# A change to a kernel

A Trainium2 kernel in raw Bass. Each change is traced through the code before it is run; then its result is given, and at the end why.

## The inputs

From the reference program:

~~~python
kernel_name = 'mk_sandwich_d2_jaxref_r8_7dfe58'
~~~

The reference program's inputs, by name, type and shape:

~~~text
L0_attn_hidden_states: float32 [1, 1024, 512]
L0_attn_Wq: float32 [512, 512]
L0_attn_Wk: float32 [128, 512]
L0_attn_Wv: float32 [128, 512]
L0_attn_Wo: float32 [512, 512]
L0_ffn_gate_w: int32 [512, 1792]
L0_ffn_gate_z: int32 [4, 1792]
L0_ffn_gate_s: float32 [4, 1792]
L0_ffn_up_w: int32 [512, 1792]
L0_ffn_up_z: int32 [4, 1792]
L0_ffn_up_s: float32 [4, 1792]
L0_ffn_down_w: int32 [1792, 512]
L0_ffn_down_z: int32 [14, 512]
L0_ffn_down_s: float32 [14, 512]
L1_attn_in_proj_w: float32 [18560, 512]
L1_attn_conv_w: float32 [10240, 1, 4]
L1_attn_conv_b: float32 [10240]
L1_attn_dt_bias: float32 [128]
L1_attn_A_log: float32 [128]
L1_attn_D: float32 [128]
L1_attn_norm_w: float32 [8192]
L1_attn_out_proj_w: float32 [512, 8192]
L1_ffn_W_gate: float32 [1376, 512]
L1_ffn_W_up: float32 [1376, 512]
L1_ffn_W_down: float32 [512, 1376]
~~~

## The kernel

This version passes the check below. Parts that the changes do not touch are left out, as marked.

~~~python
from contextlib import ExitStack
import numpy as np
import concourse.bass as bass
from concourse import mybir
F32 = mybir.dt.float32
I32 = mybir.dt.int32
ALU = mybir.AluOpType
ACT = mybir.ActivationFunctionType
AX = mybir.AxisListType
BF16 = mybir.dt.bfloat16
P = 128
S = 1024
D = 512
NT = S // P
KD = D // P
HALF = 512
NH, NKV, HD = 32, 8, 16
REP = NH // NKV
TOPK = 128
ROUNDS = TOPK // 8
# ... lines 21 to 29 stand in the diff
FORCE = 0
KEYS = [(TILE_ORDER[u // REP] + 1) * P for u in range(UNITS)]
SC_AT = [sum(KEYS[:u]) for u in range(UNITS)]
EPS = 1e-5
LOW = -1.0e30
MH, MP, MN, MG = 128, 64, 128, 8
INTER = MH * MP
GC = INTER // MG
GH = MH // MG
CT = GC // P
TAPS = 4
NORMS = 4
def build_program(nc, a, out):
    ctx = ExitStack()
    def sem(name):
        return ctx.enter_context(nc.semaphore(name))
    def psum(name, shape):
        return ctx.enter_context(nc.psum_tensor(name, shape, F32))
    def allocator(stack):
        def sb(name, shape, dt=F32):
            return stack.enter_context(nc.sbuf_tensor(name, shape, dt))
        return sb
    sb = allocator(ctx)
    pA, pB, pC, pD = (psum(n, [P, 2 * HALF]) for n in ("pA", "pB", "pC", "pD"))
    x_res = sb("x_res", [P, NT, D])
    xT = sb("xT", [P, KD, S])
    y_acc = sb("y_acc", [P, NT, D])
    ident = sb("ident", [P, P])
    tri_le = sb("tri_le", [P, P])
    tri_gt = sb("tri_gt", [P, P])
    ones = sb("ones", [P, P])
    stats = sb("stats", [P, NT, 6])
    mean_var = sb("mean_var", [P, NT, 2])
    var_eps = sb("var_eps", [P, NT])
    std = sb("std", [P, NT])
    rstd = sb("rstd", [P, NT])
    with ExitStack() as st:
        s_ = allocator(st)
        cosT = s_("cosT", [P, S])
        sinT = s_("sinT", [P, S])
        w_qk = s_("w_qk", [P, 4, KD, P])
        w_o = s_("w_o", [P, KD, D])
        qT = s_("qT", [P, S])
        kT = s_("kT", [P, S])
        v_all = s_("v_all", [P, NT, NKV, HD + 1])
# ... lines 75 to 83 stand in the diff
        future_h = s_("future_h", [P, P], BF16)
        tabs = s_("tabs", [P, 5, SELECTING])
        st6 = s_("st6", [P, SELECTING, 6])
        mean, sd, slope, neg_thr, thr, tmp = (s_(n, [P, SELECTING])
                                              for n in ("mean", "sd", "slope", "neg_thr", "thr", "tmp"))
        cur, lo, hi, gap = (s_(n, [P, SELECTING, 2]) for n in ("cur", "lo", "hi", "gap"))
        m_up, m_down = (s_(n, [P, SELECTING], I32) for n in ("m_up", "m_down"))
        cand = s_("cand", [P, SELECTING, 9])
        hot, hot2 = (s_(n, [P, SELECTING, 8]) for n in ("hot", "hot2"))
        iota8 = s_("iota8", [P, 8])
        good_n = s_("good_n", [1, 16], I32)
        good_min = s_("good_min", [1, 1], I32)
        top8 = s_("top8", [P, 8])
        row_max = s_("row_max", [P, UNITS])
        neg_max = s_("neg_max", [P, UNITS])
        inv_sum = s_("inv_sum", [P, REP])
    with ExitStack() as st:
        s_ = allocator(st)
        q_gu_i = s_("q_gu_i", [P, 2, 2, KD, P], I32)
        q_gu_z = s_("q_gu_z", [P, 2, 2, KD, P], I32)
        q_gu_s = s_("q_gu_s", [P, 2, 2, KD, P])
        q_d_i = s_("q_d_i", [P, 2, D], I32)
        q_d_z = s_("q_d_z", [P, 2, D], I32)
# ... lines 107 to 109 left out
        ff_gate = s_("ff_gate", [P, S])
        ff_h = s_("ff_h", [P, 2, S])
    with ExitStack() as st:
        s_ = allocator(st)
# ... lines 114 to 128 left out
        conv_in = s_("conv_in", [P, 2, TAPS - 1 + S])
        conv_out = s_("conv_out", [P, 2, S])
        bT = s_("bT", [P, S])
        cT = s_("cT", [P, S])
# ... lines 133 to 163 left out
    exp_ready = sem("exp_ready")
    probs_ready = sem("probs_ready")
    probs_turned = sem("probs_turned")
# ... lines 167 to 175 left out
    def dve_linker(dve):
        count = [0]
        def link(ins):
            count[0] += 1
            ins.then_inc(dve_step, 1)
            dve.wait_ge(dve_step, count[0])
# ... lines 182 to 209 left out
    def pe_turn_x(pe, n):
        for t in range(NT):
# ... lines 212 to 215 left out
            for k in range(KD):
                last = nc.tensor.transpose(dst[:, k * P:(k + 1) * P], y_acc[:, t, k * P:(k + 1) * P], ident[:, :])
# ... lines 218 to 225 left out
    def credit(eng, s, n):
        eng.sem_inc(s, n)
# ... lines 228 to 233 left out
    var_ln = [sem("var_known_a"), sem("var_known_b")]
    sd_ready = [sem("sd_ready_a"), sem("sd_ready_b")]
    sd_step = sem("sd_step")
    thr_ready = [sem("thr_ready_a"), sem("thr_ready_b")]
    act_counted = sem("act_counted")
    dve_counted = sem("dve_counted")
    pick_step = sem("pick_step")
    below_masked = sem("below_masked")
    below_ready = sem("below_ready")
    best_taken = sem("best_taken")
    good_summed = sem("good_summed")
    good_total = sem("good_total")
    good_read = sem("good_read")
    strike_step = sem("strike_step")
    chosen = sem("chosen")
    keep_ready = sem("keep_ready")
    def unit(u):
        return TILE_ORDER[u // REP], u % REP
    def keys(u):
        return (unit(u)[0] + 1) * P
    def scores_of(u):
        return sc[:, SC_AT[u]:SC_AT[u] + keys(u)]
# ... lines 256 to 262 stand in the diff
        sp.dma_start(x_res[:, :, :], a["x"]).then_inc(x_loaded, 16)
        for dst, src in ((ident, "ident"), (tri_le, "tri_le"), (tri_gt, "tri_gt"), (ones, "ones"),
                         (cosT, "cosT"), (sinT, "sinT")):
            sp.dma_start(dst[:, :], a[src]).then_inc(const_loaded, 16)
        sp.dma_start(tabs[:, :, :], a["tabs"]).then_inc(const_loaded, 16)
        sp.dma_start(w_v[:, :, :], a["w_v"]).then_inc(const_loaded, 16)
        sp.dma_start(w_o[:, :, :], a["w_o"]).then_inc(const_loaded, 16)
        with sp.Fori(0, NKV) as g:
            sp.wait_ge(qk_used, g + 1)
            sp.dma_start(w_qk[:, :], a["w_qk"][bass.ds(g, 1)].rearrange("a p m k c -> (a p) m k c"))\
                .then_inc(wqk_loaded, 16)
    def attn_pe(pe):
        pe.wait_ge(const_loaded, CONSTS)
        pe_turn_x(pe, 0)
        pe.wait_ge(xT_ready, NT)
        for t in range(NT):
            if t >= 2:
                pe.wait_ge(v_copied, t - 1)
            dst = pB[:, (t % 2) * HALF:(t % 2) * HALF + P]
            for k in range(KD):
                last = nc.tensor.matmul(dst, xT[:, k, t * P:(t + 1) * P], w_v[:, k, :],
                                        start=(k == 0), stop=(k == KD - 1))
            last.then_inc(v_ready, 1)
        pe.wait_ge(v_copied, NT)
        with pe.Fori(0, NKV) as g:
            pe.wait_ge(wqk_loaded, 16 * (g + 1))
            pe.wait_ge(good_read, 2 * g + 1)
            for m in range(4):
                ps = (pA, pB)[m % 2]
                if m < 2:
                    pe.wait_ge(scores_used, g * UNITS + 2)
# ... lines 294 to 302 left out
            pe.wait_ge(masks_ready, 2)
            for u in range(UNITS):
                t, h = unit(u)
                if u < 2:
                    pe.wait_ge(rope_used, 4 * g + 3 + u)
                else:
                    pe.wait_ge(scores_used, g * UNITS + u + 1)
                ps = (pA, pB)[u % 2]
                n = keys(u)
                for c in range(0, n, HALF):
                    e = min(n, c + HALF)
                    nc.tensor.matmul(ps[:, c:e], qT[HD * 2 * h:HD * 2 * (h + 1), t * P:(t + 1) * P],
                                     kT[HD * 2 * h:HD * 2 * (h + 1), c:e], start=True, stop=(e < n))
                nc.tensor.matmul(ps[:, n - P:n], ident_h[:, :], future_h[:, :], start=False, stop=True)\
                    .then_inc(scores_ready, 1)
            def flag(b):
                pe.wait_ge(good_summed, 2 * g + b + 1)
                pe.wait_ge(good_read, 2 * g + b + 1)
                lo_, hi_, _ = BATCHES[b]
                nc.tensor.matmul(pA[0:1, 0:hi_ - lo_], ones[:, 0:1], tmp[:, lo_ - REP:hi_ - REP],
                                 start=True, stop=True).then_inc(good_total, 1)
            def turn(u):
# ... lines 325 to 334 stand in the diff
                nk = keys(u) // P
                pe.wait_ge(probsT_ready, g * UNITS + u + 2)
                if h == 0:
                    pe.wait_ge(heads_used, g * NT + j + 1)
                at = (j % 2) * HALF + h * (HD + 1)
                for k in range(nk):
                    last = nc.tensor.matmul(pD[:, at:at + HD + 1], pT[:, u % 2, k, :],
                                            v_grp[:, k, :], start=(k == 0), stop=(k == nk - 1))
                last.then_inc(heads_ready, 1)
            for u in range(UNITS):
                if u == BATCHES[0][0]:
                    flag(0)
                if u == FLAG_B_AT:
                    flag(1)
                turn(u)
                if u >= 1:
                    weigh(u - 1)
            weigh(UNITS - 1)
        pe.wait_ge(heads_used, NKV * NT + 2)
        for t in range(NT):
            if t >= 2:
                pe.wait_ge(ao_ready, t - 1)
            dst = pA[:, (t % 2) * HALF:(t % 2 + 1) * HALF]
            for k in range(KD):
                last = nc.tensor.transpose(dst[:, k * P:(k + 1) * P], y_acc[:, t, k * P:(k + 1) * P], ident[:, :])
            last.then_inc(ao_turned, 1)
        for t in range(NT):
            pe.wait_ge(ao_ready, t + 1)
            if t >= 2:
                pe.wait_ge(wo_copied, t - 1)
            dst = pB[:, (t % 2) * HALF:(t % 2 + 1) * HALF]
            for k in range(KD):
                last = nc.tensor.matmul(dst, xT[:, k, t * P:(t + 1) * P], w_o[:, k, :],
                                        start=(k == 0), stop=(k == KD - 1))
            last.then_inc(wo_done, 1)
    def attn_act(act):
# ... lines 371 to 377 left out
        credit(act, exp_ready, UNITS)
        credit(act, act_counted, 2)
        credit(act, probsT_ready, 1)
        with act.Fori(0, NKV) as g:
            def deviation(b):
                lo, hi, _ = BATCHES[b]
                s = slice(lo - REP, hi - REP)
                act.wait_ge(var_ln[b], g + 1)
                nc.scalar.activation(sd[:, s], sd[:, s], ACT.Ln).then_inc(sd_step, 1)
                act.wait_ge(sd_step, 2 * g + b + 1)
                nc.scalar.activation(sd[:, s], sd[:, s], ACT.Exp, scale=0.5).then_inc(sd_ready[b], 1)
            def count(b, i):
                lo, _, mid = BATCHES[b]
                act.wait_ge(thr_ready[b], g * SEARCH + i + 1)
                done = g * SEARCH * sum(N_ACT) + counts_before(N_ACT, b, i)
                for u in range(lo, mid):
                    act.wait_ge(act_counted, done + u - lo + 1)
                    nc.scalar.activation(junk[:, (u - lo + counts_before(N_ACT, b, i)) % 2, 0:keys(u)], scores_of(u),
                                         ACT.Sign, bias=neg_thr[:, u - REP:u - REP + 1],
                                         accum_out=cur[:, u - REP, 1:2]).then_inc(act_counted, 1)
            def exponentials(u):
                if u < REP:
# ... lines 400 to 408 stand in the diff
                if u >= 2:
                    act.wait_ge(heads_ready, g * UNITS + u - 1)
                n = keys(u)
# ... lines 412 to 428 stand in the diff
            nc.scalar.activation(xT[:, :, t * P:(t + 1) * P], src, ACT.Copy).then_inc(ao_ready, 1)
        for t in range(NT):
            act.wait_ge(wo_done, t + 1)
            nc.scalar.activation(y_acc[:, t, :], pB[:, (t % 2) * HALF:(t % 2 + 1) * HALF], ACT.Copy).then_inc(wo_copied, 1)
        act_std(act, 1)
        act_std(act, 2)
    def attn_pool(pool):
        with pool.Fori(0, NKV) as g:
            def lower(u):
# ... lines 438 to 457 stand in the diff
        dve_norm_into(dve, link, 0, 0)
        dve.wait_ge(v_copied, NT)
        dve.wait_ge(const_loaded, CONSTS)
        nc.vector.tensor_copy(ident_h[:, :], ident[:, :]).then_inc(masks_ready, 1)
        link(nc.vector.tensor_tensor(zb[:, 0, 0:P], tri_le[:, :], ident[:, :], ALU.subtract))
        nc.vector.tensor_scalar(future_h[:, :], zb[:, 0, 0:P], LOW, None, ALU.mult).then_inc(masks_ready, 1)
        for k in range(8):
# ... lines 465 to 475 stand in the diff
            def step(ins):
                steps[0] += 1
                ins.then_inc(pick_step, 1)
                dve.wait_ge(pick_step, g * PICK_STEPS + steps[0])
            nc.vector.tensor_copy(v_grp[:, :, :], v_all[:, :, bass.ds(g, 1), :].rearrange("p t a d -> p (t a) d"))
            for m, dst in ((0, qT), (1, kT)):
                dve.wait_ge(rope_q, 4 * g + 2 * m + 1)
                nc.vector.tensor_tensor(zb[:, 0, :], pA[:, :], cosT[:, :], ALU.mult).then_inc(rope_used, 1)
                dve.wait_ge(rope_q, 4 * g + 2 * m + 2)
                nc.vector.tensor_tensor(zb[:, 1, :], pB[:, :], sinT[:, :], ALU.mult).then_inc(rope_used, 1)
                dve.wait_ge(rope_used, 4 * g + 2 * m + 2)
                nc.vector.tensor_tensor(dst[:, :], zb[:, 0, :], zb[:, 1, :], ALU.add).then_inc(qkT_ready, 1)
                dve.wait_ge(qkT_ready, 2 * g + m + 1)
            dve.sem_inc(qk_used, 1)
            def take(u):
                dve.wait_ge(scores_ready, g * UNITS + u + 1)
                dve.wait_ge(exp_ready, g * UNITS + u + 1)
                nc.vector.tensor_scalar(scores_of(u), (pA, pB)[u % 2][:, 0:keys(u)], 1.0, None, ALU.mult, ALU.max,
                                        accum_out=row_max[:, u:u + 1]).then_inc(scores_used, 1)
            def sample(u):
                dve.wait_ge(scores_used, g * UNITS + u + 3)
                return nc.vector.bn_stats(st6[:, u - REP, :], scores_of(u)[:, 0:min(SAMPLE, keys(u) - P)])
            def variance(b):
                lo, hi, _ = BATCHES[b]
                s = slice(lo - REP, hi - REP)
                nc.vector.tensor_tensor(mean[:, s], st6[:, s, 1], st6[:, s, 4], ALU.add)
                step(nc.vector.tensor_tensor(sd[:, s], st6[:, s, 2], st6[:, s, 5], ALU.add))
                nc.vector.tensor_scalar(mean[:, s], mean[:, s], 0.5, None, ALU.mult)
                nc.vector.scalar_tensor_tensor(out=sd[:, s], in0=sd[:, s], scalar=1e-20, in1=inv_n[:, s],
                                               op0=ALU.max, op1=ALU.mult).then_inc(var_ln[b], 1)
            def first_thresholds(b):
                lo_, hi_, _ = BATCHES[b]
                s = slice(lo_ - REP, hi_ - REP)
                dve.wait_ge(sd_ready[b], g + 1)
                nc.vector.tensor_tensor(slope[:, s], it[:, s], sd[:, s], ALU.mult)
                step(nc.vector.tensor_tensor(tmp[:, s], zt[:, s], sd[:, s], ALU.mult))
                step(nc.vector.tensor_tensor(cur[:, s, 0], tmp[:, s], mean[:, s], ALU.add))
                nc.vector.tensor_scalar(neg_thr[:, s], cur[:, s, 0], -1.0, None, ALU.mult).then_inc(thr_ready[b], 1)
                nc.vector.scalar_tensor_tensor(out=lo[:, s, 0], in0=sd[:, s], scalar=-6.0, in1=mean[:, s],
                                               op0=ALU.mult, op1=ALU.add)
                nc.vector.scalar_tensor_tensor(out=hi[:, s, 0], in0=sd[:, s], scalar=6.0, in1=mean[:, s],
                                               op0=ALU.mult, op1=ALU.add)
                nc.vector.tensor_copy(lo[:, s, 1], n_seen[:, s])
                step(nc.vector.memset(hi[:, s, 1], 0.0))
            def count(b, i):
                _, hi_, mid = BATCHES[b]
                before = counts_before(N_DVE, b, i)
# ... lines 523 to 529 stand in the diff
                lo_, hi_, mid = BATCHES[b]
                s, s_act = slice(lo_ - REP, hi_ - REP), slice(lo_ - REP, mid - REP)
# ... lines 532 to 538 stand in the diff
                step(nc.vector.tensor_scalar(m_down[:, s], cur[:, s, 1], AIM, None, ALU.is_lt))
                apart(dve)
                nc.vector.copy_predicated(lo[:, s, :], wide(m_up), cur[:, s, :])
                step(nc.vector.copy_predicated(hi[:, s, :], wide(m_down), cur[:, s, :]))
                if i == 0:
                    step(nc.vector.scalar_tensor_tensor(out=tmp[:, s], in0=cur[:, s, 1], scalar=AIM, in1=slope[:, s],
                                                        op0=ALU.subtract, op1=ALU.mult))
                    step(nc.vector.tensor_tensor(cur[:, s, 0], cur[:, s, 0], tmp[:, s], ALU.add))
                elif i < SEARCH - 1:
                    step(nc.vector.tensor_tensor(gap[:, s, :], hi[:, s, :], lo[:, s, :], ALU.subtract))
                    step(nc.vector.reciprocal(tmp[:, s], gap[:, s, 1]))
                    step(nc.vector.scalar_tensor_tensor(out=tmp[:, s], in0=lo[:, s, 1], scalar=AIM, in1=tmp[:, s],
                                                        op0=ALU.subtract, op1=ALU.mult))
                    step(nc.vector.tensor_tensor(tmp[:, s], tmp[:, s], gap[:, s, 0], ALU.mult))
                    step(nc.vector.tensor_tensor(cur[:, s, 0], lo[:, s, 0], tmp[:, s], ALU.subtract))
                else:
                    nc.vector.tensor_copy(cur[:, s, :], hi[:, s, :])
                    step(nc.vector.tensor_scalar(m_up[:, s], lo[:, s, 1], TOPK + 0.25, None, ALU.is_lt))
                    apart(dve)
                    step(nc.vector.copy_predicated(cur[:, s, :], wide(m_up), lo[:, s, :]))
                    step(nc.vector.tensor_copy(cand[:, s, 0], cur[:, s, 0]))
                if i < SEARCH - 1:
                    nc.vector.tensor_scalar(neg_thr[:, s], cur[:, s, 0], -1.0, None, ALU.mult)\
                        .then_inc(thr_ready[b], 1)
            def mask_below(u):
                dve.wait_ge(best_taken, g * SELECTING + u - REP + 1)
                nc.vector.tensor_scalar(zb[:, (u - REP) % 3, 0:keys(u)], scores_of(u), cur[:, u - REP, 0:1], LOW,
                                        ALU.is_ge, ALU.mult).then_inc(below_masked, 1)
            def best_below(u):
                dve.wait_ge(below_ready, g * SELECTING + u - REP + 1)
                apart(dve)
                nc.vector.max(cand[:, u - REP, 1:9], zb[:, (u - REP) % 3, 0:keys(u)]).then_inc(best_taken, 1)
            def strike_out(u):
                s_u, w_u, m_u = scores_of(u), zb[:, 0, 0:keys(u)], zb[:, 1, 0:keys(u)]
# ... lines 573 to 585 left out
                nc.vector.memset(thr[:, u - REP:u - REP + 1], LOW / 8)
# ... lines 587 to 590 left out
            def choose(b):
                lo_, hi_, _ = BATCHES[b]
                n = hi_ - lo_
                s = slice(lo_ - REP, hi_ - REP)
                dve.wait_ge(best_taken, g * SELECTING + hi_ - REP + 3)
                wide = lambda x: x[:, s].rearrange("p (u a) -> p u a", a=1).to_broadcast([P, n, 8])
                eight = iota8[:, :].rearrange("p (a k) -> p a k", a=1).to_broadcast([P, n, 8])
                step(nc.vector.tensor_scalar(tmp[:, s], cur[:, s, 1], -1.0, float(TOPK), ALU.mult, ALU.add))
                step(nc.vector.tensor_tensor(hot[:, s, :], eight, wide(tmp), ALU.is_equal))
                nc.vector.tensor_tensor(hot2[:, s, :], hot[:, s, :], cand[:, s, 1:9], ALU.mult)
                step(nc.vector.tensor_tensor(hot[:, s, :], hot[:, s, :], cand[:, s, 0:8], ALU.mult))
                nc.vector.tensor_reduce(tmp[:, s], hot2[:, s, :], AX.X, ALU.add)
                step(nc.vector.tensor_reduce(thr[:, s], hot[:, s, :], AX.X, ALU.add))
                nc.vector.tensor_tensor(tmp[:, s], tmp[:, s], thr[:, s], ALU.is_lt).then_inc(good_summed, 1)
                dve.wait_ge(good_total, 2 * g + b + 1)
                nc.vector.tensor_copy(good_n[0:1, 0:n], pA[0:1, 0:n]).then_inc(good_read, 1)
                dve.wait_ge(good_read, 2 * g + b + 2)
                step(nc.vector.tensor_reduce(good_min[0:1, 0:1], good_n[0:1, 0:n], AX.X, ALU.min))
                apart(dve)
                least = nc.vector.value_load(good_min[0:1, 0:1], min_val=0, max_val=P)
                with dve.If(least < P + FORCE):
                    for u in range(lo_, hi_):
                        found = nc.vector.value_load(good_n[0:1, u - lo_:u - lo_ + 1], min_val=0, max_val=P)
                        with dve.If(found < P + FORCE):
                            strike_out(u)
# ... lines 616 to 625 stand in the diff
                at = (j % 2) * HALF
                o = pD[:, at:at + REP * (HD + 1)].rearrange("p (h d) -> p h d", h=REP)
                nc.vector.reciprocal(inv_sum[:, :], o[:, :, HD]).then_inc(inv_ready, 1)
                dve.wait_ge(inv_ready, g * NT + j + 1)
                dst = y_acc[:, t, bass.ds(g * (REP * HD), REP * HD)].rearrange("p (h d) -> p h d", h=REP)
                nc.vector.tensor_tensor(dst, o[:, :, 0:HD],
                                        inv_sum[:, :].rearrange("p (h a) -> p h a", a=1).to_broadcast([P, REP, HD]),
                                        ALU.mult).then_inc(heads_used, 1)
# ... lines 634 to 665 stand in the diff
            for i in range(a1 - a0):
                u = b0 + i
                if u < b1:
# ... lines 669 to 681 stand in the diff
            assert steps[0] == PICK_STEPS, steps[0]
        dve.wait_ge(wo_copied, NT)
        dve_residual(dve, link, 1)
    def ffn_plan(name, nf, quant, w_gu_src, w_d_src, norm):
        names = ("gu_raw_used", "d_raw_used", "gu_ready", "d_ready", "gu_used",
                 "d_used", "gate_ready", "silu_ready", "up_ready", "h_ready", "down_ready", "added", "dq_step")
        sems = {s: sem(f"{name}_{s}") for s in names}
        for s in ("gu_loaded", "d_loaded"):
            sems[s] = [sem(f"{name}_{s}_{p}") for p in ("even", "odd")]
        return dict(sems, nf=nf, quant=quant, gu=w_gu_src, d=w_d_src, norm=norm, pairs=(nf - 1) // 2)
    def ffn_steps(eng, f, step, first, tail):
        first()
        with eng.Fori(0, f["pairs"]) as j:
            for p in range(2):
                step(2 * j + 1 + p, (1 + p) % 2, j + p)
        for it in range(2 * f["pairs"] + 1, f["nf"]):
            tail(it, it % 2, it // 2)
    def ffn_loads(sp, f):
        gu_free = f["gu_raw_used"] if f["quant"] else f["gu_used"]
        d_free = f["d_raw_used"] if f["quant"] else f["d_used"]
        def load(it, par, nth):
            sp.wait_ge(gu_free, it + 1)
# ... lines 704 to 723 left out
    def ffn_pe(pe, f):
# ... lines 725 to 739 left out
        def down(it, par, nth):
# ... lines 741 to 745 left out
            for t in range(NT):
                pe.wait_ge(f["added"], it * NT + t + 1)
                ps = (pC, pD)[t // 2 % 2][:, (t % 2) * HALF:(t % 2 + 1) * HALF]
                nc.tensor.matmul(ps, ff_h[:, par, t * P:(t + 1) * P], w_d[:, par, :], start=True, stop=True)\
                    .then_inc(f["down_ready"], 1)
        def step(it, par, nth):
            gate_up(it, par, nth)
            down(it - 1, 1 - par, nth - 1 + par)
        ffn_steps(pe, f, step, lambda: gate_up(0, 0, 0), step)
        down(f["nf"] - 1, (f["nf"] - 1) % 2, (f["nf"] - 1) // 2)
    def ffn_act(act, f):
        act_copy_xT(act, f["norm"])
        credit(act, f["silu_ready"], 1)
# ... lines 759 to 763 left out
    def ffn_dve(dve, f, link):
        dve.wait_ge(xn_turned, (f["norm"] + 1) * NT)
        link(nc.vector.memset(y_acc[:, :, :], 0.0))
        credit(dve, f["h_ready"], 1)
        credit(dve, f["added"], 4)
        credit(dve, f["gu_used"], 2)
        credit(dve, f["d_used"], 2)
        if f["quant"]:
            credit(dve, f["gu_raw_used"], 2)
            credit(dve, f["d_raw_used"], 2)
# ... lines 774 to 800 left out
        def add_down(it, par):
            for t in range(NT):
                dve.wait_ge(f["down_ready"], it * NT + t + 1)
                ps = (pC, pD)[t // 2 % 2][:, (t % 2) * HALF:(t % 2 + 1) * HALF]
# ... lines 805 to 812 left out
        def step(it, par, nth):
            hidden(it, par)
            unpack_gu(it + 1, 1 - par, nth + par)
            add_down(it - 1, 1 - par)
            unpack_d(it + 1, 1 - par, nth + par)
# ... lines 818 to 820 left out
        ffn_steps(dve, f, step if f["quant"] else tail, first, tail)
# ... lines 822 to 864 left out
    def mamba_pe(pe):
# ... lines 866 to 874 left out
        for ps, tri in ((pB, tri_le), (pC, tri_gt), (pD, ones)):
# ... lines 876 to 880 left out
        credit(pe, m["quad_done"], 2)
        credit(pe, m["decay_raw"], 2)
        with pe.Fori(0, MG) as g:
# ... lines 884 to 892 left out
            def turn_hs(c):
                ps = (pB, pC)[c % 2]
                pe.wait_ge(m["silu_ready"], g * NC + c + 2)
                pe.wait_ge(m["hs_copied"], g * CT + c + 1)
                for z in range(NT):
                    last = nc.tensor.transpose(ps[:, z * P:(z + 1) * P], conv_out[:, c % 2, z * P:(z + 1) * P], ident[:, :])
# ... lines 899 to 913 left out
            def turn_g(z):
# ... lines 915 to 919 left out
                for c in range(CT):
                    last = nc.tensor.transpose(pC[:, c * P:(c + 1) * P], y_tok[:, c * P:(c + 1) * P], ident[:, :])
# ... lines 922 to 931 left out
            for z in range(NT):
# ... lines 933 to 944 left out
                nc.tensor.transpose(pD[:, P:2 * P], bT[:, tok], ident[:, :]).then_inc(m["cb_raw"], 1)
# ... lines 946 to 968 left out
                if z:
                    turn_g(z - 1)
                    pe.wait_ge(m["gT_ready"], g * NT + z + 1)
                    for half in range(2):
                        last = nc.tensor.matmul(pC[:, half * HALF:(half + 1) * HALF], cT[:, tok],
# ... lines 974 to 976 left out
                if z < NT - 1:
# ... lines 978 to 981 left out
                    for half in range(2):
                        last = nc.tensor.matmul(pC[:, half * HALF:(half + 1) * HALF], b_tok[:, :],
# ... lines 984 to 987 left out
    def mamba_act(act):
# ... lines 989 to 993 left out
        nc.scalar.activation(x_dt[:, :], x_dt[:, :], ACT.Exp, scale=-1.0).then_inc(m["dt_act"], 1)
        nc.scalar.activation(a_neg[:, :], a_neg[:, :], ACT.Exp).then_inc(m["dt_act"], 1)
# ... lines 996 to 998 left out
        for dst, ps in ((e_start, pB), (e_end, pC), (e_chunk, pD)):
            nc.scalar.activation(dst[:, :, :].rearrange("p t h -> p (t h)"), ps[:, :], ACT.Exp)\
                .then_inc(m["decays_ready"], 1)
        credit(act, m["hbc_used"], 2)
        credit(act, m["gate_w_used"], 1)
        credit(act, m["proj_copied"], 2)
        credit(act, m["silu_ready"], 1)
        credit(act, m["hs_copied"], 2)
        credit(act, m["gate_silu"], 1)
        credit(act, m["gT_ready"], 1)
        credit(act, m["decay_ready"], 2)
        with act.Fori(0, MG) as g:
# ... lines 1011 to 1017 left out
            def copy_hs(c):
                act.wait_ge(m["turned"], g * CT + c + 1)
                nc.scalar.activation(hs[:, :, c * P:(c + 1) * P], (pB, pC)[c % 2][:, :].rearrange("p (z c) -> p z c", c=P),
# ... lines 1021 to 1034 left out
            def group_norm(z):
# ... lines 1036 to 1042 left out
                nc.scalar.activation(grp_rstd[:, :], ln_v[:, :], ACT.Exp, scale=-0.5).then_inc(m["rstd_ready"], 1)
            def copy_gT(z):
# ... lines 1045 to 1047 left out
                nc.scalar.activation(gT[:, :, :].rearrange("p c t -> p (c t)"), pC[:, :], ACT.Copy)\
                    .then_inc(m["gT_ready"], 1)
            for z in range(NT):
# ... lines 1051 to 1062 left out
                for j in range(NQ):
# ... lines 1064 to 1067 left out
                    nc.scalar.activation(decay[:, j % 2].rearrange("p h l -> p (h l)"), ps, ACT.Exp)\
# ... lines 1069 to 1073 left out
    def mamba_pool(pool):
        pool.wait_ge(m["dtA_ready"], 1)
        pool.wait_ge(m["dt_step"], 5)
        credit(pool, m["skip_ready"], 1)
# ... lines 1078 to 1108 left out
    def mamba_dve(dve, link):
# ... lines 1110 to 1131 left out
        credit(dve, m["conv_w_used"], 1)
        credit(dve, m["bc_used"], 1)
        credit(dve, m["out_w_used"], 1)
        credit(dve, m["conv_ready"], 2)
        credit(dve, m["g_ready"], 1)
        credit(dve, m["y_read"], 1)
        credit(dve, m["out_added"], 1)
        with dve.Fori(0, MG) as g:
            dve.wait_ge(m["conv_w_loaded"], 16 * (g + 1))
            for c in range(NC):
# ... lines 1142 to 1148 left out
                nc.vector.tensor_scalar(o, conv_in[:, c % 2, TAPS - 1:TAPS - 1 + S], w_conv[:, c, TAPS - 1:TAPS],
                                        w_conv[:, c, TAPS:TAPS + 1], ALU.mult, ALU.add).then_inc(m["conv_step"], 1)
                for k in range(TAPS - 2, -1, -1):
                    dve.wait_ge(m["conv_step"], own + TAPS - 1 - k)
                    ins = nc.vector.scalar_tensor_tensor(out=o, in0=conv_in[:, c % 2, k:k + S],
# ... lines 1154 to 1162 left out
            def variance(z):
                dve.wait_ge(m["sq_ready"], g * NT + z + 1)
                nc.vector.tensor_scalar(ssq[:, :], ssq[:, :], 1.0 / GC, EPS, ALU.mult, ALU.add).then_inc(m["v_ready"], 1)
# ... lines 1166 to 1173 left out
            for z in range(NT):
                dve.wait_ge(m["cb_raw"], g * NT + z + 1)
                nc.vector.tensor_tensor(cb[:, :], pD[:, 0:P], tri_le[:, :], ALU.mult).then_inc(m["cb_ready"], 1)
                if z:
                    variance(z - 1)
# ... lines 1179 to 1186 left out
                if z:
# ... lines 1188 to 1190 left out
                    nc.vector.tensor_tensor(by_head(y_off[:, :]), by_head(pC[:, :]), bcast(heads(e_start, z, g), MP),
# ... lines 1192 to 1204 left out
                if z < NT - 1:
                    if z:
# ... lines 1207 to 1210 left out
                        nc.vector.tensor_tensor(state[:, :], pC[:, :], state[:, :], ALU.add).then_inc(m["state_ready"], 1)
                    else:
                        dve.wait_ge(m["state_raw"], g * (NT - 1) + z + 1)
                        nc.vector.tensor_copy(state[:, :], pC[:, :]).then_inc(m["state_ready"], 1)
                else:
                    dve.sem_inc(m["y_step"], 1)
            variance(NT - 1)
# ... lines 1218 to 1221 left out
    def _(sp):
# ... lines 1223 to 1232 left out
    def _(pe):
# ... lines 1234 to 1238 left out
    def _(act):
# ... lines 1240 to 1249 left out
    def _(pool):
# ... lines 1251 to 1253 left out
    def _(dve):
# ... lines 1255 to 1267 left out
def rope_constants():
    inv = (1.0 / np.float32(10000.0) ** (np.arange(0, HD, 2, dtype=np.float32) / HD)).astype(np.float32)
    freqs = np.outer(np.arange(S, dtype=np.float32), inv).astype(np.float32)
    emb = np.concatenate([freqs, freqs], axis=-1)
    sign = np.where(np.arange(HD) < HD // 2, -1.0, 1.0).astype(np.float32)
    cos, sin = np.zeros((2, P, S), np.float32)
# ... lines 1274 to 1277 left out
def search_tables():
# ... lines 1279 to 1281 left out
    tabs = np.zeros((P, 5, SELECTING), np.float32)
    for i in range(SELECTING):
# ... lines 1284 to 1289 left out
def lay_out(x, wq, wk, wv, wo, gate_w, gate_z, gate_s, up_w, up_z, up_s, down_w, down_z, down_s,
# ... lines 1291 to 1294 left out
    arrays = {
        "x": x.reshape(NT, P, D).transpose(1, 0, 2),
        "ident": np.eye(P, dtype=np.float32), "ones": np.ones((P, P), np.float32),
# ... lines 1298 to 1350 left out
def kernel(**inputs):
# ... lines 1352 to 1357 left out
    out = nc.dram_tensor("out_dram", (S, D), F32, kind="ExternalOutput").ap()
    build_program(nc, aps, out.rearrange("(t p) d -> p t d", p=P))
    r = _run(nc, [{n + "_dram": w for n, w in arrays.items()}], core_ids=[0])
    return r.results[0]["out_dram"].reshape(1, S, D)
~~~

## The check

Each version is built for the chip and then run in the instruction-level simulator with its race detector on. The run must end, and the outputs must be finite and agree with the reference within bounds. A version can fail by a data race, a semaphore race, a deadlock, NaN or inf, wrong values, a read of memory that it has not written, or a refusal by the build. The simulator fills memory that was never written with NaN and refuses most reads of bytes that still belong to an earlier tile.

## Change 1, to the kernel above

~~~diff
--- before.py
+++ after.py
@@ -21,9 +21,15 @@
 UNITS = NT * REP
 SELECTING = UNITS - REP
 TILE_ORDER = [0, 7, 5, 2, 1, 6, 4, 3]
-BATCHES = ((4, 20, 15), (20, 32, 29))
+BATCHES = ((4, 20, 12), (20, 32, 27))
 FLAG_B_AT = 17
 SEARCH = 5
+EARLY = 3
+PER_ROUND = 4
+COUNT_ORDER = [(0, i) for i in range(EARLY)] + [(b, i + (EARLY if b == 0 else 0)) for i in range(SEARCH)
+                                                for b in (1, 0) if b or i + EARLY < SEARCH]
+LATE_EVERY = 5
+EXPS = 3
 AIM = 124.5
 SAMPLE = 256
 PICK_STEPS = 90
@@ -75,9 +81,9 @@
         v_grp = s_("v_grp", [P, NT, HD + 1])
         sc = s_("sc", [P, sum(KEYS)])
         zb = s_("zb", [P, 3, S])
-        kb = s_("kb", [P, 2, S])
+        dve_junk = s_("dve_junk", [P, 2, S], BF16)
         junk = s_("junk", [P, 2, S], BF16)
-        ex = s_("ex", [P, 2, S])
+        ex = s_("ex", [P, EXPS, S])
         w_v = ex[:, 0, 0:KD * P].rearrange("p (k c) -> p k c", k=KD)
         pT = s_("pT", [P, 2, NT, P])
         ident_h = s_("ident_h", [P, P], BF16)
@@ -256,7 +262,7 @@
     N_ACT = [mid - lo for lo, _, mid in BATCHES]
     N_DVE = [hi - mid for _, hi, mid in BATCHES]
     def counts_before(n, b, i):
-        return i * sum(n) + (n[0] if b else 0)
+        return sum(n[b_] for b_, _ in COUNT_ORDER[:COUNT_ORDER.index((b, i))])
     def batch_of(u):
         return 0 if u < BATCHES[1][0] else 1
     def attn_loads(sp):
@@ -325,10 +331,10 @@
                 if u < REP:
                     pe.wait_ge(exp_ready, g * UNITS + UNITS + u + 1)
                 else:
-                    pe.wait_ge(probs_ready, g * SELECTING + u - REP + 3)
+                    pe.wait_ge(probs_ready, g * SELECTING + u - REP + 1)
                 pe.wait_ge(probsT_ready, g * UNITS + u + 1)
                 for k in range(keys(u) // P):
-                    last = nc.tensor.transpose(pC[:, k * P:(k + 1) * P], ex[:, u % 2, k * P:(k + 1) * P], ident[:, :])
+                    last = nc.tensor.transpose(pC[:, k * P:(k + 1) * P], ex[:, u % EXPS, k * P:(k + 1) * P], ident[:, :])
                 last.then_inc(probs_turned, 1)
             def weigh(u):
                 j, h = divmod(u, REP)
@@ -400,9 +406,9 @@
                     act.wait_ge(neg_max_ready, g + 1)
                 elif u == BATCHES[0][0] or u == BATCHES[1][0]:
                     act.wait_ge(chosen, 2 * g + batch_of(u) + 1)
-                if u >= 2:
-                    act.wait_ge(probs_turned, g * UNITS + u - 1)
-                nc.scalar.activation(ex[:, u % 2, 0:keys(u)], scores_of(u), ACT.Exp, bias=neg_max[:, u:u + 1],
+                if u >= EXPS:
+                    act.wait_ge(probs_turned, g * UNITS + u - EXPS + 1)
+                nc.scalar.activation(ex[:, u % EXPS, 0:keys(u)], scores_of(u), ACT.Exp, bias=neg_max[:, u:u + 1],
                                      scale=1.0 / float(np.sqrt(HD))).then_inc(exp_ready, 1)
             def copy_probs(u):
                 act.wait_ge(probs_turned, g * UNITS + u + 1)
@@ -412,17 +418,16 @@
                 nc.scalar.activation(pT[:, u % 2, 0:n // P, :], pC[:, 0:n].rearrange("p (n c) -> p n c", c=P),
                                      ACT.Copy).then_inc(probsT_ready, 1)
             deviation(0)
-            count(0, 0)
-            deviation(1)
-            count(1, 0)
-            for i in range(1, SEARCH):
-                count(0, i)
-                count(1, i)
+            for b, i in COUNT_ORDER:
+                if (b, i) == (1, 0):
+                    deviation(1)
+                count(b, i)
+            for u in range(EXPS - 1):
+                exponentials(u)
             for u in range(UNITS):
-                exponentials(u)
-                if u >= 1:
-                    copy_probs(u - 1)
-            copy_probs(UNITS - 1)
+                if u + EXPS - 1 < UNITS:
+                    exponentials(u + EXPS - 1)
+                copy_probs(u)
         for t in range(NT):
             act.wait_ge(ao_turned, t + 1)
             src = pA[:, (t % 2) * HALF:(t % 2 + 1) * HALF].rearrange("p (k c) -> p k c", k=KD)
@@ -438,20 +443,8 @@
                 z = zb[:, (u - REP) % 3, 0:keys(u)]
                 pool.wait_ge(below_masked, g * SELECTING + u - REP + 1)
                 nc.gpsimd.tensor_tensor(z, scores_of(u), z, ALU.add).then_inc(below_ready, 1)
-            def drop(u):
-                e = ex[:, u % 2, 0:keys(u)]
-                pool.wait_ge(keep_ready, g * SELECTING + u - REP + 1)
-                pool.wait_ge(exp_ready, g * UNITS + UNITS + u + 1)
-                nc.gpsimd.tensor_tensor(e, e, kb[:, u % 2, 0:keys(u)], ALU.mult).then_inc(probs_ready, 1)
-            (a0, a1, _), (b0, b1, _) = BATCHES
-            for u in range(a0, a1):
+            for u in range(REP, UNITS):
                 lower(u)
-            for i in range(a1 - a0):
-                if b0 + i < b1:
-                    lower(b0 + i)
-                drop(a0 + i)
-            for u in range(b0, b1):
-                drop(u)
     def attn_dve(dve, link):
         link(nc.vector.memset(v_all[:, :, :, HD:HD + 1], 1.0))
         dve.wait_ge(x_loaded, 16)
@@ -465,11 +458,10 @@
             link(nc.vector.memset(iota8[:, k:k + 1], float(k)))
         credit(dve, heads_used, 2)
         credit(dve, best_taken, 3)
-        credit(dve, dve_counted, 3)
+        credit(dve, dve_counted, 2)
         credit(dve, qk_used, 1)
         credit(dve, scores_used, 2)
         credit(dve, good_read, 1)
-        credit(dve, probs_ready, 2)
         zt, it, inv_n, half_n, n_seen = (tabs[:, i, :] for i in range(5))
         with dve.Fori(0, NKV) as g:
             steps = [0]
@@ -523,7 +515,7 @@
                 done = g * SEARCH * sum(N_DVE) + before
                 for u in range(mid, hi_):
                     dve.wait_ge(dve_counted, done + u - mid + 1)
-                    nc.vector.tensor_scalar(zb[:, (before + u - mid) % 3, 0:keys(u)], scores_of(u),
+                    nc.vector.tensor_scalar(dve_junk[:, (before + u - mid) % 2, 0:keys(u)], scores_of(u),
                                             cur[:, u - REP, 0:1], None, ALU.is_ge, ALU.add,
                                             accum_out=cur[:, u - REP, 1:2]).then_inc(dve_counted, 1)
             def narrow(b, i):
@@ -532,7 +524,7 @@
                 pair = [P, hi_ - lo_, 2]
                 wide = lambda mask: mask[:, s].rearrange("p (u a) -> p u a", a=1).to_broadcast(pair)
                 dve.wait_ge(act_counted, g * SEARCH * sum(N_ACT) + counts_before(N_ACT, b, i) + N_ACT[b] + 2)
-                dve.wait_ge(dve_counted, g * SEARCH * sum(N_DVE) + counts_before(N_DVE, b, i) + N_DVE[b] + 3)
+                dve.wait_ge(dve_counted, g * SEARCH * sum(N_DVE) + counts_before(N_DVE, b, i) + N_DVE[b] + 2)
                 step(nc.vector.scalar_tensor_tensor(out=cur[:, s_act, 1], in0=cur[:, s_act, 1], scalar=0.5,
                                                     in1=half_n[:, s_act], op0=ALU.mult, op1=ALU.add))
                 nc.vector.tensor_scalar(m_up[:, s], cur[:, s, 1], AIM, None, ALU.is_ge)
@@ -616,10 +608,11 @@
                         with dve.Else():
                             dve.nop()
                 dve.sem_inc(chosen, 1)
-            def keep(u):
-                dve.wait_ge(probs_ready, g * SELECTING + u - REP + 1)
-                nc.vector.tensor_scalar(kb[:, u % 2, 0:keys(u)], scores_of(u), thr[:, u - REP:u - REP + 1], None,
-                                        ALU.is_ge).then_inc(keep_ready, 1)
+            def drop(u):
+                e = ex[:, u % EXPS, 0:keys(u)]
+                dve.wait_ge(exp_ready, g * UNITS + UNITS + u + 1)
+                nc.vector.scalar_tensor_tensor(out=e, in0=scores_of(u), scalar=thr[:, u - REP:u - REP + 1], in1=e,
+                                               op0=ALU.is_ge, op1=ALU.mult).then_inc(probs_ready, 1)
             def finish_tile(j):
                 t = TILE_ORDER[j]
                 dve.wait_ge(heads_ready, g * UNITS + j * REP + REP)
@@ -634,32 +627,41 @@
             (a0, a1, _), (b0, b1, _) = BATCHES
             for u in range(a0):
                 take(u)
-            for b in range(2):
-                for u in range(*BATCHES[b][:2]):
-                    take(u)
-                    if u > BATCHES[b][0]:
-                        sample(u - 1)
-                step(sample(BATCHES[b][1] - 1))
-                if b:
-                    first_thresholds(0)
-                    count(0, 0)
-                variance(b)
+            def search(b, i):
+                if i:
+                    narrow(b, i - 1)
+                else:
+                    first_thresholds(b)
+                count(b, i)
+            for u in range(a0, a1):
+                take(u)
+                if u > a0:
+                    sample(u - 1)
+            step(sample(a1 - 1))
+            variance(0)
+            for u in range(b0, b1):
+                take(u)
+                if u > b0:
+                    sample(u - 1)
+                if (u - b0) % PER_ROUND == 0 and (u - b0) // PER_ROUND < EARLY:
+                    search(0, (u - b0) // PER_ROUND)
+            step(sample(b1 - 1))
+            variance(1)
             nc.vector.tensor_scalar(neg_max[:, :], row_max[:, :], -1.0 / float(np.sqrt(HD)), None, ALU.mult)\
                 .then_inc(neg_max_ready, 1)
-            first_thresholds(1)
-            for i in range(SEARCH):
-                if i:
-                    count(0, i)
-                    narrow(1, i - 1)
-                count(1, i)
-                narrow(0, i)
+            late = COUNT_ORDER[COUNT_ORDER.index((0, SEARCH - 1)) + 2:]
+            for b, i in COUNT_ORDER[EARLY:-len(late)]:
+                search(b, i)
+            narrow(0, SEARCH - 1)
             mask_below(a0)
             mask_below(a0 + 1)
-            narrow(1, SEARCH - 1)
             for u in range(a0, a1):
                 if u + 2 < a1:
                     mask_below(u + 2)
                 best_below(u)
+                if (u - a0 + 1) % LATE_EVERY == 0 and (u - a0 + 1) // LATE_EVERY <= len(late):
+                    search(*late[(u - a0 + 1) // LATE_EVERY - 1])
+            narrow(1, SEARCH - 1)
             choose(0)
             mask_below(b0)
             mask_below(b0 + 1)
@@ -669,13 +671,13 @@
                     if u + 2 < b1:
                         mask_below(u + 2)
                     best_below(u)
-                keep(a0 + i)
+                drop(a0 + i)
                 if i >= 2 and (i - 2) % REP == 0:
                     finish_tile((a0 + i) // REP - 1)
                 if i == FLAG_B_AT - a0 - 1:
                     choose(1)
             for u in range(b0, b1):
-                keep(u)
+                drop(u)
                 if (u - 2) % REP == 0:
                     finish_tile(u // REP - 1)
             finish_tile(NT - 1)
~~~

### Trace

1. Hunks in order.
 - Constants: `BATCHES` midpoints 12 and 27; new `EARLY`, `PER_ROUND`, `COUNT_ORDER`, `LATE_EVERY`, `EXPS = 3`.
 - Buffers: `kb` (8 KiB) goes, `dve_junk` (BF16, 4 KiB) comes, `ex` grows to three slots.
 - `counts_before` follows `COUNT_ORDER`.
 - PE `turn`: the `probs_ready` target drops by 2; slot `u % EXPS`.
 - ACT `exponentials`: `probs_turned` wait for the third unit back, slot `u % EXPS`.
 - ACT main order: counts by `COUNT_ORDER`; exponentials run two units ahead of `copy_probs`.
 - Pool: `drop` removed, only `lower` remains.
 - DVE credits: `dve_counted` 2, `probs_ready` none.
 - DVE `count` writes `dve_junk`; `narrow` adds 2.
 - DVE `keep` becomes `drop`, writing `ex` in place.
 - DVE main order: search rounds among takes and among `best_below`.

2. Space: `kb` gave 2 x 1024 x 4 = 8192 bytes per partition. `dve_junk` takes 2 x 1024 x 2 = 4096 and the third `ex` slot 4096. The net is zero. `w_v` aliases `ex[:, 0, 0:512]`, still inside slot 0.

3. Do the two engines walk the counts alike? `COUNT_ORDER` is (0,0),(0,1),(0,2),(1,0),(0,3),(1,1),(0,4),(1,2),(1,3),(1,4). DVE issues (0,0..2) among the takes at u = 20, 24, 28. `index((0,4))` is 6, so `late` is entries 8 and 9, (1,3) and (1,4), and `COUNT_ORDER[3:-2]` is (1,0),(0,3),(1,1),(0,4),(1,2). The late rounds come after u - a0 + 1 = 5 and 10; the trip at 15 gives 3 > 2 and is skipped. The order agrees with ACT.

4. Do the count semaphores add up? N_ACT = 8, 7 and N_DVE = 8, 5. For (0,1) on DVE, `before` = 8, and the first wait in g = 0 is `dve_counted >= 9`. With credit 2 this means 7 counts are complete, so one may still be open in the other slot of `dve_junk`. `narrow(0, 0)` wants 0 + 8 + 2 = 10: all eight are complete. The last entry (1,4) has `before` = 5 x 8 + 4 x 5 = 60, and its narrow wants 67 = 65 + 2. ACT works alike: (0,0) ends at 8 + 2. These close.

5. Does a DVE count in the take loop read unfinished scores? `step(sample(a1 - 1))` waits for `scores_used >= g * UNITS + 22` at u = 19, which with credit 2 means 20 takes are complete. Batch 0 occupies units 4 to 19. ACT's count is behind `thr_ready[0]`, which follows that point. `deviation(1)` sits after counts (0,0..2), and DVE reaches `variance(1)` having waited only on (0,0) and (0,1); ACT needs `thr_ready[0]` at 3, raised by `narrow(0, 1)`. This phase makes no cycle.

6. Is the new `drop` legal and ordered? It is a scalar_tensor_tensor with two fp32 SBUF inputs starting at partition 0, plus a [P, 1] scalar. It waits for `exp_ready` at g*32 + 32 + u + 1, so unit u's exponential is complete. Its increment of `probs_ready` brings it to u - REP + 1 per group, what `turn` waits for without credit. Slot u % 3 is rewritten only when `probs_turned` shows unit u - 3 transposed. The access is ordered.

7. Pool lost `drop`, with its `keep_ready` and `exp_ready` waits. `lower` keeps `below_masked`, and units 4 to 31 come in the order DVE masks them. `zb` has three slots; `mask_below(u + 2)` waits through `best_taken` with credit 3, and the counts no longer write `zb`. This closes.

8. Can ACT, two units ahead, stall before something PE needs? The new ACT order is exp 0, exp 1; then exp 2, copy 0; exp 3, copy 1; exp 4, copy 2. For u = 4 the code says `elif u == BATCHES[0][0] or u == BATCHES[1][0]:` then `act.wait_ge(chosen, 2 * g + batch_of(u) + 1)`. With g = 0 that is `chosen >= 1`. The only printed increment is `dve.sem_inc(chosen, 1)` at the end of `choose`, and the printed DVE credit list has none for `chosen`. So copy 2 is behind the end of `choose(0)`.

9. What does `choose(0)` need? It raises `good_summed`, then runs `dve.wait_ge(good_total, 2 * g + b + 1)`, that is `good_total >= 1`. That increment comes from the matmul in `flag(0)` on PE, whose result the next DVE line copies from `pA`. PE calls it at `if u == BATCHES[0][0]: flag(0)`, so at u = 4, after the trips u = 0 to 3 have been issued: turn 0; turn 1, weigh 0; turn 2, weigh 1; turn 3, weigh 2.

10. Can PE reach u = 4 without copy 2? `turn(3)` has `pe.wait_ge(probsT_ready, g * UNITS + u + 1)`, that is 4. ACT credits 1 and adds one per copy: after copies 0 and 1 the value is 3. The fourth increment is copy 2. Even past that, `weigh(2)` waits for g*32 + 2 + 2 = 4. So PE stops at `turn(3)`, before `flag(0)`.

11. The ring is therefore: ACT at exp 4 waits for `chosen`; DVE in `choose(0)` waits for `good_total`; PE at `turn(3)` waits for `probsT_ready` = 4; that is ACT's copy 2, queued behind exp 4. Is there an escape through another engine? Pool touches none of these semaphores. In the old order, exp 4 preceded copy 3 and followed copy 2, so PE passed `turn(3)` and `weigh(2)` and reached `flag(0)`. `BATCHES[0][0]` is still 4, so the flag did not move to match the longer lead. The Trainium skill's hang page names an unsatisfiable set of semaphore waits as a usual cause of hangs.

12. The second flag, briefly: exp 20 now precedes copy 18, and `flag(1)` stands before turn 17, which follows weigh 15. Copy 15 runs well before exp 20, and `choose(1)` follows drop 16, which is what turn 16 needs. That side has no such ring; the fault is in batch 0 alone.

13. Weighing: steps 4 to 7 show accesses ordered up to that point, with nothing in the printed lines that would race or be refused sooner. The ring in step 11 depends on no timing and occurs in the first group, g = 0. Forecast: the run is expected to stop with PE, ACT and DVE waiting on each other.

Verdict before the run: it deadlocks (chance of passing: 3 in 100).

### Result

The version deadlocked.

~~~text
DeadlockException: Deadlock detected!
simulate(): machine quiescent with 14 timeline(s) still parked — deadlock:
  Core 0: DVE waits for PE, PE waits for ACT, ACT waits for DVE.
  The program has branches, so an instruction said to be still to come may never run.
  Core 0: DVE is stuck at I-5944 (TensorCopy, kernel.py:598): good_total (Sem148) is 0 and must be >= 1. PE I-684 (Matmult, kernel.py:328) would add 1, but comes 3 instructions after I-679, where PE is stuck; 1 more instruction would add to it.
  Core 0: PE is stuck at I-679 (Matmult, kernel.py:337): probsT_ready (Sem120) is 3 and must be >= 4. ACT I-3203 (Activation, kernel.py:418) adds 1 on each pass of its loop, and ACT is stuck in that loop at I-3212; 31 more instructions would add to it.
  Core 0: ACT is stuck at I-3212 (EventSemaphore, just before kernel.py:411): chosen (Sem151) is 0 and must be >= 1. DVE I-6619 (EventSemaphore, just before kernel.py:557) would add 1, but comes 360 instructions after I-5944,
~~~

## Trying a fix

Step 11 found this ring: the message's `good_total` 0 of 1 (DVE), `probsT_ready` 3 of 4 (PE) and `chosen` 0 of 1 (ACT) are its three waits. The repair must issue `flag(0)` before `turn(3)`, which first needs copy 2; `flag(1)` already stands early enough.

~~~diff
--- before.py
+++ after.py
@@ -349,5 +349,5 @@
                 last.then_inc(heads_ready, 1)
             for u in range(UNITS):
-                if u == BATCHES[0][0]:
+                if u == BATCHES[0][0] - EXPS + 2:
                     flag(0)
                 if u == FLAG_B_AT:
~~~

The flag now stands at u = 3. Before it, `turn(2)` and `weigh(1)` need `probsT_ready` 3, which the credit and copies 0 and 1 supply. `choose(0)` can then release exponential 4 and copy 2. `pA` is free because `good_summed` follows every take. For `flag(1)`, copy 15 precedes exponential 20. The remaining risk is a race that the stop hid in later drops, group boundaries or left-out reuse of the resized buffers. Chance of passing: 85 in 100.

The patched version passed the check.

The run confirms that `flag(0)` at u = 3 ends the ring and that no other fault stops this check; the patched version was not run on a chip. It cures the fault and keeps the two-unit lead. It adds no wait to turn 3 and weigh 2 that ACT's order did not already impose: both need copy 2, which stands behind exponential 4 and so behind `chosen`, and `choose(0)` raises that after `good_summed`. The word "must" in the try is too strict: by the same waits, issuing copy 2 before exponential 4 on ACT would also end the ring (not run), but it would shorten the lead at that point. `FLAG_B_AT = 17` is not tied to `EXPS`, so a larger `EXPS` calls for a recount there.

## Why change 1 failed

The rule is in the code: what raises `chosen` must not depend on a copy that ACT issues behind its wait for `chosen`.



A chip would hang as well (not run): the Trainium skill's page on debugging hangs names an unsatisfiable set of semaphore waits as a usual cause.

The trace in hindsight. The forecast of a deadlock was right, and steps 8 to 11 decided it. Step 8 leaned on the printed credits while part of ACT's opening is left out; the message's count for `chosen` settles that no credit was hidden there. Step 12's claim that `flag(1)` meets no such ring is borne out by the patched version, which moves `flag(0)` alone.

Step 6 says that slot u % 3 "is rewritten only when `probs_turned` shows unit u - 3 transposed". That holds from u = 3 on: `if u >= EXPS:` leaves out the first three units of a group. From the second group on, ACT has there already waited for `probs_turned` in the previous group's last copy. The conclusion stands, and the patched version passes with those lines unchanged.

Step 4 says of the first wait of count (0, 1) on DVE that "one may still be open". That follows from this wait alone, but not in the program: `search(0, 1)` runs `narrow(0, 0)` first, whose wait for 10 already shows all eight counts complete. The sums in that step are right.

To carry over. When one engine is made to run further ahead of its own copies, find each wait in the part run ahead and check that what satisfies it does not need work that the same engine now issues behind it, through the other engines' program order.
